# A change to a kernel

A Trainium2 kernel in raw Bass. Each change is traced through the code before it is run; then its result is given, and at the end why.

## The inputs

From the reference program:

~~~python
kernel_name = 'mk_flamingo_gated_d1_seqx_r2_d42bd2'
~~~

The reference program's inputs, by name, type and shape:

~~~text
x: float32 [8, 224, 512]
ctx_1024: float32 [8, 750, 512]
g_xattn: float32 [1]
g_ffn: float32 [1]
L0_xattn_Wq: float32 [512, 512]
L0_xattn_Wkv: float32 [512, 1024]
L0_xattn_Wout: float32 [512, 512]
L0_xattn_gm: float32 [512]
L0_xattn_bm: float32 [512]
L0_xattn_gl: float32 [512]
L0_xattn_bl: float32 [512]
L0_ffn_W_fc: float32 [2048, 512]
L0_ffn_W_proj: float32 [512, 2048]
~~~

## The kernel

This version passes the check below. Parts that the changes do not touch are left out, as marked.

~~~python
from contextlib import ExitStack
import concourse.bass as bass
from concourse import mybir
F32 = mybir.dt.float32
F32R = mybir.dt.float32r
BF16 = mybir.dt.bfloat16
ALU = mybir.AluOpType
ACT = mybir.ActivationFunctionType
AX = mybir.AxisListType
P = 128
EPS = 1e-5
LOWEST = -3.0e38
BETA = 0.9
THRESHOLD = 1.0
STEPS = 5
def flamingo_block(nc, x, ctx_in, g_xattn, g_ffn, Wq, Wkv, Wout, gm, bm, gl, bl, WfcT, WprojT, out):
    B, L, D = x.shape
    T = ctx_in.shape[1]
    F = WfcT.shape[1]
    DH = 64
    HEADS = D // DH
    DC = D // P
    LT = L // 2
    CTX_TILES = 6
    CT = T // CTX_TILES
    TILES = CTX_TILES + 2
    KEYS = T + L
# ... lines 28 to 33 stand in the diff
    ROWS = [CT] * CTX_TILES + [LT] * 2
    AT = [t * CT for t in range(CTX_TILES)] + [T, T + LT]
    STEPS_S = TILES // 2
    COPIES = 2 * STEPS_S
    FOLDS = 2 * (STEPS_S - 1)
    VF = 6
    VL = TILES - VF
    GROUP_AT = [0, 4 * CT, KEYS]
    PASSES = ((0, 0), (0, 1), (1, 0))
    TG = 512
    GROUPS = -(-B * L // TG)
    LAST_TG = B * L - (GROUPS - 1) * TG
    FC = F // P
    assert CT * CTX_TILES == T and CT <= P and HALF <= 512 and D == 512
    assert 0 < LAST_TG <= TG // 2 and DC == 4 and LAST_TG % P == 0 and GROUPS == 4
    TOK = [TG, TG, LAST_TG, TG]
    NT = [n // P for n in TOK]
    T0 = [sum(NT[:g]) for g in range(GROUPS + 1)]
    FINAL = GROUPS - 1
    UNITS = [(0, 0, TG, 0), (1, 0, TG, 1), (2, 0, TG, 2), (3, 0, TG // 2, 3), (3, TG // 2, TG // 2, 0)]
    MOMENTS = [11, 11, 8]
    SMALL = TOK.index(LAST_TG)
    x_flat = x.rearrange("b l d -> (b l) d")
    out_flat = out.rearrange("b l d -> (b l) d")
    x1_dram = nc.dram_tensor("x1_scratch", (B * L, D), F32, kind="Internal").ap()
    keep = ExitStack()
    with keep:
        def sb(stack, name, shape, dt=F32):
            return stack.enter_context(nc.sbuf_tensor(name, shape, dt))
        def sem(name):
            return keep.enter_context(nc.semaphore(name))
        ident = sb(keep, "ident", [P, P])
        ident_b = sb(keep, "ident_b", [P, P], BF16)
        ones = sb(keep, "ones", [P, DH])
        gate_in = sb(keep, "gate_in", [P, 2])
        gate = sb(keep, "gate", [P, 2])
        halfneg = sb(keep, "halfneg", [P, TILES])
        bn = sb(keep, "bn", [P, TILES, 6])
        mv = sb(keep, "mv", [P, TILES, 2])
# ... lines 73 to 79 stand in the diff
        vectors = sb(keep, "vectors", [4 * DC, P])
        gain = sb(keep, "gain", [P, 4, DC])
        shift = sb(keep, "shift", [P, 3, DC, 2])
        dshift = sb(keep, "dshift", [P, DC])
        score = keep.enter_context(nc.psum_tensor("score", [P, 4, 512], F32))
        work = [keep.enter_context(nc.psum_tensor(f"work{i}", [P, 512], F32)) for i in range(2)]
        maxes = keep.enter_context(nc.psum_tensor("maxes", [P, 512], F32))
        heads_out = keep.enter_context(nc.psum_tensor("heads_out", [P, 512], F32))
        a = ExitStack()
        offsets = sb(a, "offsets", [P, 2, DC, 2 * P], F32R)
        xin = sb(a, "xin", [P, TILES, D])
        wq = sb(a, "wq", [P, 2, DC, D], F32R)
        wk = sb(a, "wk", [P, 2, DC, D], F32R)
        wv = sb(a, "wv", [P, 2, DC, D], F32R)
        xT = sb(a, "xT", [P, 2, DC, KEYS + 2 * XO], F32R)
# ... lines 95 to 101 stand in the diff
        mx = sb(a, "mx", [P, 2, L])
        dsum = sb(a, "dsum", [P, 4, L])
        on32 = sb(a, "on32", [P, L])
        oT = sb(a, "oT", [P, 2, PAIRS, L], F32R)
        wo = sb(a, "wo", [P, 2, DC, D], F32R)
        xres = sb(a, "xres", [P, 2, D])
        a.close()
        bb = ExitStack()
        zt = sb(bb, "zt", [P, 4, D])
        zT = sb(bb, "zT", [P, 2, DC, TG], F32R)
        wf = sb(bb, "wf", [P, 2, FC, DC * P], F32R)
        neuron = sb(bb, "neuron", [P, 2 * DC * TG])
        relu = sb(bb, "relu", [P, 2, TG])
        h32 = sb(bb, "h32", [P, 2, TG])
        hT = sb(bb, "hT", [P, 3, 2, TG], F32R)
        wp = sb(bb, "wp", [P, 2, FC, D], F32R)
        fin = sb(bb, "fin", [P, 4, D])
        spikes = sb(bb, "spikes", [P, DC * TG], BF16)
        ysmall = sb(bb, "ysmall", [P, DC * LAST_TG])
        bb.close()
        UPS = 6
        LAG = 2
        SLOTS = 8
        PIECES = [("up", j) for j in range(UPS)] + [("down", j) for j in range(UPS - LAG)]
        for j in range(UPS, FC):
            PIECES += [("up", j), ("down", j - LAG)]
        PIECES += [("down", j) for j in range(FC - LAG, FC)]
        AHEAD = 2 * UPS + 2
        def with_neurons(j):
            at = AHEAD + 2 * (j - UPS)
            return range(at, min(at + 2, len(PIECES)))
# ... lines 133 to 139 left out
        def z_bank(g, i):
            return score[:, i, :] if g == 0 else (work[0], work[1], maxes, heads_out)[i][:, :]
        def spike_bank(n):
            return (maxes, heads_out)[n % 2][:, 0:D // 2].bitcast(BF16)
# ... lines 144 to 160 left out
        def out_bank(b, i):
            return (heads_out, maxes)[i][:, :] if isinstance(b, int) else work[i][:, :]
        def up_bank(j):
            return work[j % 2]
        ident_ready = sem("ident_ready")
# ... lines 166 to 183 left out
        pair_in = [sem(f"pair_in{i}") for i in range(TILES // 2)]
        ends_in = [sem(f"ends_in{i}") for i in range(2)]
        pad_ready = sem("pad_ready")
        first_ve = sem("first_ve")
        first_root = sem("first_root")
        first_rstd = sem("first_rstd")
        ln_act = sem("ln_act")
        ln_pool = sem("ln_pool")
        ends_hi = sem("ends_hi")
        first_shift = sem("first_shift")
        late_shift = sem("late_shift")
        x_in = [sem(f"x_in{i}") for i in range(TILES)]
        bn_done = sem("bn_done")
        mv_done = sem("mv_done")
        ve_done = sem("ve_done")
        rstd_done = sem("rstd_done")
        root_done = sem("root_done")
        ln_done = sem("ln_done")
        tr_done = sem("tr_done")
        xhi_done = sem("xhi_done")
        xlo_done = sem("xlo_done")
        kq_mm = sem("kq_mm")
        kq_hi = sem("kq_hi")
        kq_done = sem("kq_done")
        v_mm = sem("v_mm")
        v_done = sem("v_done")
        v_lat = sem("v_lat")
        s_mm = sem("s_mm")
# ... lines 212 to 217 stand in the diff
        sub_done = sem("sub_done")
        exp_done = sem("exp_done")
        dchain = sem("dchain")
        dsum_done = sem("dsum_done")
        last_sum = sem("last_sum")
        pv_mm = sem("pv_mm")
        pv_done = sem("pv_done")
        rden_done = sem("rden_done")
        on_done = sem("on_done")
        ohi_done = sem("ohi_done")
        o_done = sem("o_done")
        wo_mm = sem("wo_mm")
        x1_done = [sem(f"x1_done{i}") for i in range(2)]
        res_in = [sem(f"res_in{i}") for i in range(2)]
        x1_out = [sem(f"x1_out{i}") for i in range(2)]
        fw_in = [sem(f"fw_in{i}") for i in range(SLOTS)]
        fw_hi = sem("fw_hi")
        fw_lo = sem("fw_lo")
        zt_in = sem("zt_in")
        fin_in = sem("fin_in")
        g_bn = sem("g_bn")
        g_mv = sem("g_mv")
        g_ve = sem("g_ve")
        g_rstd = sem("g_rstd")
        g_root = sem("g_root")
        z_done = sem("z_done")
        zt_mm = sem("zt_mm")
        z_hi = sem("z_hi")
# ... lines 246 to 261 left out
        block = keep.enter_context(nc.Block())
        def tile_src(b, t):
            if t < CTX_TILES:
                return ctx_in[b, AT[t]:AT[t] + CT, :]
            return x[b, (t - CTX_TILES) * LT:(t - CTX_TILES + 1) * LT, :]
        EVEN = 112
        def first_tiles(lo, hi):
            return ctx_in[0, lo * CT:hi * CT, :].rearrange("(t r) d -> r t d", r=CT)
        LN_ACT = (0, 2, 5, 7)
        LN_POOL = (1, 3, 4, 6)
        bm_columns = gain[:, 1, :].rearrange("p (k o) -> p k o", o=1).to_broadcast([P, DC, P - LT])
        end_columns = gain[:, 1::2, :].rearrange("p v k -> p k v")
        ENDS = (slice(0, XO), slice(XO + KEYS, KEYS + 2 * XO))
# ... lines 275 to 285 left out
        def _(sp):
            def load_tile(b, t):
                sp.dma_start(xin[0:ROWS[t], t, :], tile_src(b, t)).then_inc(x_in[t], 16)
            def load_residual(b, i):
                sp.dma_start(xres[0:LT, i, :], x[b, i * LT:(i + 1) * LT, :]).then_inc(res_in[i], 16)
# ... lines 291 to 295 left out
            def residual(b, last):
                for i in range(2):
                    sp.wait_ge(x1_done[i], b + 2)
                    rows = x1_dram.rearrange("(b i r) d -> b i r d", b=B, i=2)[b, i]
                    sp.dma_start(rows, xres[0:LT, i, :]).then_inc(x1_out[i], 16)
# ... lines 301 to 303 left out
            def load_weight(i, w, at):
                sp.dma_start(at, w.rearrange("(k p) n -> p k n", p=P)).then_inc(w_in[i], 16)
            def first_pair(i):
                if i < CTX_TILES // 2:
                    src = first_tiles(2 * i, 2 * i + 2)[0:EVEN]
                else:
                    src = x[0].rearrange("(t r) d -> r t d", r=LT)
# ... lines 311 to 313 left out
            for i in range(2):
                sp.dma_start(staged[0][:, 2 * i:2 * i + 2, :],
                             Wkv[2 * i * P:2 * (i + 1) * P, 0:D].rearrange("(k p) n -> p k n", p=P)).then_inc(wk_in[i], 16)
# ... lines 317 to 320 left out
            load_weight(2, Wkv[:, D:2 * D], staged[2])
# ... lines 322 to 342 left out
            def store_units():
# ... lines 344 to 349 left out
                for i in range(2):
                    two = slice(2 * i, 2 * i + 2)
                    sp.wait_ge(fin_done, T0[FINAL] + DC + i)
                    sp.dma_start(rows[:, two, cut:D], fin[:, two, cut:D]).then_inc(fin_out, 16)
# ... lines 354 to 366 left out
            sp.wait_ge(s_mm, (NA * PAIRS - 1) * STEPS_S)
# ... lines 368 to 385 left out
        def _(pe):
            def product(bank, lhs, rhs, chunks, passes=PASSES):
                n = 0
                for i, j in passes:
                    for k in range(chunks):
                        mm = pe.matmul(bank, lhs(i, k), rhs(j, k), start=(n == 0),
                                       stop=(n == len(passes) * chunks - 1))
                        n += 1
                return mm
            def transposes(b, g, first=False):
                pe.wait_ge(ln_done, (b - 1) * TILES + 4 * (g + 1))
                for k in range(DC):
                    if g == 1:
                        pe.wait_ge(xlo_done, b * 2 * DC + (k + 1))
                    elif not first:
                        pe.wait_ge(top_done, b * PAIRS * FOLDS - FOLDS - (2 if k < 2 else 0))
                    for t in range(4 * g, 4 * g + 4):
                        at = AT[t] - GROUP_AT[g]
                        mm = pe.transpose(score[:, k, at:at + ROWS[t]], xin[0:ROWS[t], t, k * P:(k + 1) * P],
                                          ident[0:ROWS[t], 0:ROWS[t]])
                    mm.then_inc(tr_done, 1)
            def keys_queries(b, c, us=range(3), first=False):
                cols = slice(c * P, (c + 1) * P)
                for u in us:
# ... lines 410 to 423 left out
                    ends = XO if with_shift(c, u, first) else 0
                    lo, hi = ((XO - ends, XO + HALF), (XO + HALF, XO + KEYS), (XO + T, XO + KEYS + ends))[u]
                    product(bank[:, 0:hi - lo], lambda i, k: (wk if u < 2 else wq)[:, i, k, cols],
                            lambda i, k: xT[:, i, k, lo:hi], DC).then_inc(kq_mm, 1)
            def values(b, t):
# ... lines 429 to 434 left out
                    pe.wait_ge(v_done, b * VF + (t - 1))
                elif t == 6:
                    pe.wait_ge(v_done, b * VF + 6)
                else:
                    pe.wait_ge(kq_done, b * 12 + 9)
                product(value_bank(t)[0:ROWS[t], :], lambda i, k: xT[:, i, k, XO + AT[t]:XO + AT[t] + ROWS[t]],
                        lambda i, k: wv[:, i, k, :], DC).then_inc(v_mm, 1)
            def scores(b, p, half, first=False, last=False):
                s = p % 2
                pe.wait_ge(kq_done, b * 12 + (3 * p + 3))
                n = b * PAIRS + p
                for k in (2 * half, 2 * half + 1):
                    if k >= 2:
                        pe.wait_ge(*((s_copied, n * COPIES + 2) if k == 2 else (top_done, n * FOLDS + 2)))
                    elif p == 3 and last:
                        pe.wait_ge(z_lo, 2 * k + 2)
                    elif p == 3:
                        pe.wait_ge(xlo_done, b * 2 * DC + (3 * DC + 2 * k + 2))
                    elif first:
                        pe.wait_ge(xlo_done, DC + 2 * k + 2)
                    else:
                        pe.wait_ge(top_done, n * FOLDS - (2 if k == 0 else 0))
                    for t in (2 * k, 2 * k + 1):
                        for n_, (i, j) in enumerate(PASSES):
                            for e in range(2):
                                rows = slice(e * DH, (e + 1) * DH)
                                mm = pe.matmul(score[0:ROWS[t], 2 * (k % 2) + e, t % 2 * L:(t % 2 + 1) * L],
                                               kst[rows, s, i, AT[t]:AT[t] + ROWS[t]], qst[rows, s, j, :],
# ... lines 463 to 484 stand in the diff
                    pe.wait_ge(on_done, b * PAIRS + p)
                pe.wait_ge(exp_done, b * HEADS + (2 * p + 2))
                for t in range(TILES):
                    if t >= VF:
                        pe.wait_ge(v_lat, b * VL + (t - VF + 1))
                    for e in range(2):
                        h = 2 * p + e
                        mm = pe.matmul(bank[e * DH:(e + 1) * DH, 0:L], vals[0:ROWS[t], t, h * DH:(h + 1) * DH],
                                       probs[0:ROWS[t], h % 4, t * L:(t + 1) * L],
                                       start=(t == 0), stop=(t == TILES - 1))
                mm.then_inc(pv_mm, 1)
            def totals(b, p, bank=heads_out):
                if bank is heads_out:
                    pe.wait_ge(dsum_done, b * PAIRS + (p + 1))
                else:
                    pe.wait_ge(last_sum, 4)
                for e in range(2):
                    mm = pe.matmul(bank[e * DH:(e + 1) * DH, L:2 * L], ones[0:CT, :],
                                   dsum[0:CT, (2 * p + e) % 4, :], start=True, stop=True)
                mm.then_inc(pv_done, 1)
            def out_projection(b, last):
                pe.wait_ge(o_done, b * PAIRS + PAIRS)
                for i in range(2):
                    if not last:
                        pe.wait_ge(v_done, b * VF + (VF + i + 3))
                    product(out_bank(b, i)[0:LT, :], lambda m, p: oT[:, m, p, i * LT:(i + 1) * LT],
                            lambda k, p: wo[:, k, p, :], PAIRS).then_inc(wo_mm, 1)
            def group_transpose(g, i):
                pe.wait_ge(z_done, T0[g] + (i + 1))
                bank = z_bank(g, i)
                for k in range(DC):
                    mm = pe.transpose(bank[:, k * P:(k + 1) * P], zt[:, i, k * P:(k + 1) * P], ident[:, :])
                mm.then_inc(zt_mm, 1)
            def up(g, j, lo=0, hi=len(PASSES)):
# ... lines 519 to 528 left out
                for m in range(lo, hi):
                    w, a_ = PASSES[m]
                    for k in range(DC):
                        mm = pe.matmul(up_bank(j)[:, 0:n], wf[:, w, j, k * P:(k + 1) * P], zT[:, a_, k, 0:n],
                                       start=(m == 0 and k == 0), stop=(m == len(PASSES) - 1 and k == DC - 1))
                if hi == len(PASSES):
                    mm.then_inc(up_mm, 1)
            def down(g, j, ds=range(DC)):
# ... lines 537 to 541 left out
                for d in ds:
                    for m, (w, a_) in enumerate(PASSES):
                        mm = pe.matmul(score[:, d, 0:n], wp[:, w, j, d * P:(d + 1) * P], h_part(g, j, a_)[:, 0:n],
                                       start=(j == 0 and m == 0), stop=(j == FC - 1 and m == 2))
                    if j == FC - 1:
                        mm.then_inc(y_mm, 1)
                    elif d == DC - 1:
                        mm.then_inc(down_mm, 1)
# ... lines 550 to 595 left out
            def last_batch(b):
# ... lines 597 to 609 left out
                for i in range(4):
                    pe.wait_ge(top_done, (b * PAIRS + 2) * FOLDS + (4 if i < 2 else 6))
# ... lines 612 to 629 left out
                attend(b, 3, maxes)
                totals(b, 3, maxes)
                up(0, 5)
                pe.wait_ge(top_done, NA * PAIRS * FOLDS)
# ... lines 634 to 637 left out
            def row_product(w, at, ready):
                product(heads_out[:, :], lambda i, k: offsets[:, i, k, at:at + P], lambda i, k: w[:, i, k, :], DC,
                        passes=((0, 0), (1, 0), (0, 1))).then_inc(ready, 1)
            def row_columns(ready, done):
                pe.wait_ge(ready, 1)
                for c in range(DC):
                    mm = pe.transpose(maxes[:, c * P:(c + 1) * P], vrow[:, c * P:(c + 1) * P], ident[:, :])
                mm.then_inc(done, 1)
            def first_transposes(*ts):
                for t in ts:
# ... lines 648 to 652 left out
                    at = AT[t] - GROUP_AT[g]
                    for k in range(DC):
                        if g == 1 and t == 4:
                            pe.wait_ge(xlo_done, k + 1)
                        mm = pe.transpose(score[:, k, at:at + ROWS[t]], xin[0:ROWS[t], t, k * P:(k + 1) * P],
                                          ident[0:ROWS[t], 0:ROWS[t]])
                        if t == 4 * g + 3:
                            mm.then_inc(tr_done, 1)
            def warm(n):
                for i in range(n):
                    pe.transpose(maxes[:, i % DC * P:(i % DC + 1) * P], ident[:, :], ident[:, :])
# ... lines 664 to 666 left out
            pe.transpose(heads_out[:, 0:4 * DC], vectors[:, :], ident[0:4 * DC, 0:4 * DC]).then_inc(vec_mm, 1)
# ... lines 668 to 707 left out
            def last_down(at, n, bank, back, after):
# ... lines 709 to 711 left out
                for j in range(FC):
                    for m, (w, a_) in enumerate(PASSES):
                        mm = pe.matmul(score[:, bank, 0:n], wp[:, w, j, d * P:(d + 1) * P],
                                       h_part(FINAL, j, a_)[:, at:at + n],
                                       start=(j == 0 and m == 0), stop=(j == FC - 1 and m == 2))
                    if j == FC - 1:
                        mm.then_inc(y_mm, 1)
                    if j == after:
                        unit_back(back)
            def spikes_back(g, *tiles):
# ... lines 722 to 725 left out
                for i in tiles:
# ... lines 727 to 729 left out
                    for k in range(DC):
                        mm = pe.transpose(bank[:, k * P:(k + 1) * P], spikes[:, k * n + i * P:k * n + (i + 1) * P],
                                          ident_b[:, :])
                    mm.then_inc(spkT_mm, 1)
            def unit_back(u):
                d, at, n, _ = UNITS[u]
                pe.wait_ge(spk_done, FINAL * 2 + (u + 1))
                pe.wait_ge(fin_done, T0[FINAL] + u - 1)
                last = spikes[:, d * TG + at:d * TG + at + n]
                bank = spike_bank(T0[FINAL] + u) if u == 0 else (maxes, heads_out)[(T0[FINAL] + u) % 2]
                if u > 0:
                    pe.wait_ge(step_spk, 4 * u)
                for i in range(n // P):
                    tile = slice(i * P, (i + 1) * P)
                    if u == 0:
                        mm = pe.transpose(bank[:, tile], last[:, tile], ident_b[:, :])
                    else:
                        for k in range(5):
                            mm = pe.matmul(bank[:, tile], step_spikes(u)[:, k, tile] if k < 4 else last[:, tile],
                                           ident_b[:, :], start=(k == 0), stop=(k == 4))
                mm.then_inc(spkT_mm, 1)
# ... lines 751 to 812 left out
        def _(act):
            def copy_scores(b, p, *steps, first=False):
                if not first and steps[0] == 0:
                    act.wait_ge(pv_mm, b * PAIRS + (p - 1))
                    act.wait_ge(dsum_done, b * PAIRS + (p - 1))
                for k in steps:
                    act.wait_ge(s_mm, (b * PAIRS + p) * STEPS_S + (k + 1))
                    r = ROWS[2 * k]
                    for e in range(2):
                        act.activation(probs[0:r, (2 * p + e) % 4, 2 * k * L:(2 * k + 2) * L],
                                       score[0:r, 2 * (k % 2) + e, 0:2 * L], ACT.Copy).then_inc(s_copied, 1)
            def exponentials(b, h):
                act.wait_ge(sub_done, b * HEADS + (h + 1))
                act.activation(probs[0:CT, h % 4, 0:CTX_TILES * L], probs[0:CT, h % 4, 0:CTX_TILES * L], ACT.Exp)
                act.activation(probs[0:LT, h % 4, CTX_TILES * L:], probs[0:LT, h % 4, CTX_TILES * L:],
                               ACT.Exp).then_inc(exp_done, 1)
            def kq_hi_parts(b, c, *us, first=False):
                s = c % 2
                if not first or c == 2:
                    act.wait_ge(s_mm, b * PAIRS * STEPS_S + (c - 1) * STEPS_S)
                for u in us:
                    act.wait_ge(kq_mm, b * 12 + (kq_index(c, u, first) + 1))
                    bank = kq_bank(c, u, first)
                    ends = XO if with_shift(c, u, first) else 0
                    if ends:
                        done = first_shift if first else late_shift
                        n = FIRST_SHIFTS.index((c, u)) + 1 if first else b * 3 + (LATE_SHIFTS.index((c, u)) + 1)
                        at = 0 if u == 0 else L
                        act.activation(shift[:, u // 2, c, :], bank[:, at:at + ends], ACT.Copy).then_inc(done, 1)
# ... lines 842 to 850 left out
                    else:
                        act.activation(qst[:, s, 0, :], bank[:, 0:L], ACT.Identity,
# ... lines 853 to 868 left out
            def copy_values(b, *ts):
                act.wait_ge(pv_mm, b * PAIRS)
# ... lines 871 to 873 left out
            def hi_chunks(b, g, *ks):
                for k in ks:
# ... lines 876 to 879 left out
                    if g == 0:
                        act.activation(xT[:, 0, k, XO:XO + 4 * CT], score[:, k, 0:4 * CT], ACT.Copy,
                                       scale=gain[:, 0, k:k + 1]).then_inc(xhi_done, 1)
                    else:
                        act.activation(xT[:, 0, k, XO + 4 * CT:XO + T], score[:, k, 0:2 * CT], ACT.Copy,
                                       scale=gain[:, 0, k:k + 1])
                        act.activation(xT[:, 0, k, XO + T:XO + KEYS], score[:, k, 2 * CT:2 * CT + L], ACT.Copy,
                                       scale=gain[:, 2, k:k + 1]).then_inc(xhi_done, 1)
            def heads_hi(b, p):
                act.wait_ge(on_done, b * PAIRS + (p + 1))
# ... lines 890 to 920 left out
            def squares(g, j):
# ... lines 922 to 930 left out
            def last_batch(b):
# ... lines 932 to 955 left out
                squares(0, 0)
# ... lines 957 to 959 left out
                squares(0, 1)
# ... lines 961 to 963 left out
                squares(0, 2)
                relus(0, 4)
                act.wait_ge(pv_done, NA * PAIRS)
# ... lines 967 to 970 left out
                squares(0, 3)
                relus(0, 5)
                split_weights(10, 11)
                squares(0, 4)
                split_weights(12, 13)
                squares(0, 5)
# ... lines 977 to 1036 left out
            act.dma_start(xin[EVEN:CT, 0:4, :], first_tiles(0, 4)[EVEN:CT]).then_inc(ends_in[0], 16)
            for i, v in enumerate((gm, bm, gl, bl)):
                act.dma_start(vectors[i * DC:(i + 1) * DC, :],
                              v.rearrange("(k p) -> k p", p=P)).then_inc(vec_in, 16)
            act.dma_start(xin[EVEN:CT, 4:CTX_TILES, :], first_tiles(4, CTX_TILES)[EVEN:CT]).then_inc(ends_in[1], 16)
            act.wait_ge(const_ready, 4)
            act.activation(gate[:, 0:1], halfneg[:, 0:1], ACT.Copy)
            act.wait_ge(vec_mm, 1)
            act.activation(gain[:, :, :], heads_out[:, 0:4 * DC].rearrange("p (v k) -> p v k", v=4),
                           ACT.Copy).then_inc(gain_ready, 1)
            act.wait_ge(gain_ready, 1)
            for end in ENDS:
                act.activation(xT[:, 0, :, end], end_columns, ACT.Copy).then_inc(ends_hi, 1)
            act.activation(offsets[:, 0, :, LT:P], bm_columns, ACT.Copy).then_inc(shift_hi, 1)
            first_norm(0)
            split_hi(0, wk, 0, 1)
            first_norm(2)
            split_hi(0, wk, 2, 3)
            hi_chunks(0, 0, 0, 1, 2, 3)
            first_norm(5)
            first_norm(7)
            split_hi(1, wq, 0, 1)
            hi_chunks(0, 1, 0, 1, 2, 3)
            kq_hi_parts(0, 0, 0, first=True)
            split_hi(1, wq, 2, 3)
            kq_hi_parts(0, 1, 0, first=True)
            act.wait_ge(dshift_done, 1)
            act.activation(offsets[:, 0, :, 0:LT], dshift[:, :].rearrange("p (k o) -> p k o", o=1)
                           .to_broadcast([P, DC, LT]), ACT.Copy).then_inc(shift_hi, 1)
# ... lines 1066 to 1072 stand in the diff
            kq_hi_parts(0, 2, 0, first=True)
            split_hi(3, wo, 0, 1, 2, 3)
            kq_hi_parts(0, 2, 1, first=True)
            take_row(v_row_mm, v_row)
            act.wait_ge(small_in, 32)
            act.activation(gate[:, :], gate_in[:, :], ACT.Tanh).then_inc(gate_half, 1)
            act.wait_ge(w_lo[2], DC)
            act.wait_ge(w_lo[3], DC)
            copy_values(0, 0)
            act.wait_ge(v_shift_mm, 1)
            act.activation(shift[:, 2, :, 0:1], maxes[:, :].rearrange("p (c r) -> p c r", c=DC)[:, :, LT:LT + 1],
                           ACT.Copy).then_inc(v_shift, 1)
            copy_values(0, 1)
            copy_scores(0, 1, 0, 1, first=True)
            copy_values(0, 2)
            exponentials(0, 0)
            copy_scores(0, 1, 2, 3, first=True)
            act.wait_ge(v_shift, 1)
            with act.Fori(0, NA - 1) as b:
                batch(b)
            last_batch(NA - 1)
            def take_y(g):
                n = TOK[g]
                if g != SMALL:
                    act.wait_ge(spk_done, g * 2)
                act.wait_ge(fw_lo, len(PIECES))
                for d in range(DC):
                    act.wait_ge(y_mm, g * DC + (d + 1))
                    act.activation(y_at(g)[:, d * n:(d + 1) * n], score[:, d, 0:n], ACT.Copy).then_inc(y_done, 1)
            def group(g):
                for j in range(UPS if g == 0 else 0, FC):
# ... lines 1104 to 1106 left out
                    squares(g, j)
# ... lines 1108 to 1115 left out
            def final_group():
                for j in range(FC):
                    relus(FINAL, j)
                    squares(FINAL, j)
                act.wait_ge(spk_done, FINAL * 2)
                for u, (d, at, n, bank) in enumerate(UNITS):
                    y = neuron[:, d * TG + at:d * TG + at + n]
                    act.wait_ge(y_mm, FINAL * DC + (u + 1))
                    act.activation(y, score[:, bank, 0:n], ACT.Copy).then_inc(y_done, 1)
                    if u == 0:
                        continue
                    if u > 2:
                        act.wait_ge(spkT_mm, T0[FINAL] + u - 1)
                    for k in range(4):
                        if k == 0:
                            act.wait_ge(y_done, FINAL * DC + (u + 1))
                        else:
                            act.wait_ge(lif, FINAL * LIF_OPS + 12 + 8 * (u - 1) + 2 * k)
                        act.wait_ge(step_spk, max(4 * (u - 1) + k - 1, 0))
                        act.activation(relu[:, k % 2, 0:n], y if k == 0 else mem_at(u, k - 1), ACT.Relu,
                                       bias=eps[:, 2:3], scale=1.0 if k == 0 else -1.0).then_inc(over, 1)
                        act.wait_ge(over, 4 * (u - 1) + k + 1)
                        act.activation(step_spikes(u)[:, k, :], relu[:, k % 2, 0:n], ACT.Sign).then_inc(step_spk, 1)
            for g in range(FINAL):
                group(g)
            final_group()
        @block.vector
        def _(dve):
            def folds(b, p, *steps):
                n = (b * PAIRS + p) * FOLDS
                for k in steps:
                    dve.wait_ge(s_copied, (b * PAIRS + p) * COPIES + (2 * k + 2))
                    r = ROWS[2 * k]
                    for e in range(2):
                        other = probs[0:r, (2 * p + e) % 4, 0:2 * L] if k == 1 else top[0:r, e, :]
                        if k > 1:
                            dve.wait_ge(top_done, n + (2 * k - 3 + e))
# ... lines 1153 to 1172 stand in the diff
                for u in us:
                    bank = kq_bank(c, u, first)
                    dve.wait_ge(kq_hi, b * 12 + (kq_index(c, u, first) + 1))
                    if u < 2:
                        parts = ((0, HALF, 0),) if u == 0 else ((HALF, T, 0), (T, KEYS, 1))
                        at = parts[0][0] - (XO if u == 0 and with_shift(c, u, first) else 0)
                        for lo, hi, v in parts:
                            ins = dve.scalar_tensor_tensor(kst[:, s, 1, lo:hi], bank[:, lo - at:hi - at],
                                                           shift[:, 0, c, v:v + 1], kst[:, s, 0, lo:hi].bitcast(F32),
                                                           ALU.add, ALU.subtract)
                        ins.then_inc(kq_done, 1)
                    else:
                        dve.scalar_tensor_tensor(qst[:, s, 1, :], bank[:, 0:L], shift[:, 1, c, 1:2],
                                                 qst[:, s, 0, :].bitcast(F32),
                                                 ALU.add, ALU.subtract).then_inc(kq_done, 1)
            def latent_values(b, t):
                dve.wait_ge(pv_mm, b * PAIRS)
                dve.wait_ge(v_mm, b * TILES + (t + 1))
                dve.tensor_tensor(vals[0:LT, t, :], value_bank(t)[0:LT, :], vrow[0:LT, :],
                                  ALU.add).then_inc(v_lat, 1)
            def last_sums(b):
                v = probs[:, 2:4, :]
                dve.wait_ge(exp_done, b * HEADS + HEADS)
                dve.tensor_tensor(top[0:CT], v[0:CT, :, 0:2 * L], v[0:CT, :, 2 * L:4 * L], ALU.add).then_inc(last_sum, 1)
                dve.wait_ge(last_sum, 1)
                dve.tensor_tensor(top[0:CT], top[0:CT], v[0:CT, :, 4 * L:6 * L], ALU.add).then_inc(last_sum, 1)
                dve.wait_ge(last_sum, 2)
                dve.tensor_tensor(top[0:LT], top[0:LT], v[0:LT, :, 6 * L:8 * L], ALU.add).then_inc(last_sum, 1)
                dve.wait_ge(last_sum, 3)
                dve.tensor_tensor(dsum[0:CT, 2:4, :], top[0:CT, :, 0:L], top[0:CT, :, L:2 * L],
                                  ALU.add).then_inc(last_sum, 1)
            def normalise(b, p, bank=heads_out):
                dve.wait_ge(pv_done, b * PAIRS + (p + 1))
                n = b * PAIRS + p
                if p > 0:
                    dve.wait_ge(o_done, n)
                dve.reciprocal(on32[:, :], bank[:, L:2 * L]).then_inc(rden_done, 1)
                dve.wait_ge(rden_done, n + 1)
                dve.tensor_tensor(on32[:, :], bank[:, 0:L], on32[:, :], ALU.mult).then_inc(on_done, 1)
            def heads_lo(b, p):
                dve.wait_ge(ohi_done, b * PAIRS + (p + 1))
# ... lines 1214 to 1243 left out
            def lo_chunks(b, g):
                for k in range(DC):
                    dve.wait_ge(xhi_done, b * 2 * DC + (g * DC + k + 1))
                    parts = ((0, 4 * CT, 0),) if g == 0 else ((4 * CT, T, 0), (T, KEYS, 2))
                    at = GROUP_AT[g]
                    for lo, hi, v in parts:
                        ins = dve.scalar_tensor_tensor(xT[:, 1, k, XO + lo:XO + hi], score[:, k, lo - at:hi - at],
                                                       gain[:, v, k:k + 1],
                                                       xT[:, 0, k, XO + lo:XO + hi].bitcast(F32),
                                                       ALU.mult, ALU.subtract)
                    ins.then_inc(xlo_done, 1)
            def gated_residual(b, i):
                dve.wait_ge(wo_mm, b * 2 + (i + 1))
                dve.wait_ge(res_in[i], b * 16 + 16)
                dve.scalar_tensor_tensor(xres[0:LT, i, :], out_bank(b, i)[0:LT, :], gate[0:LT, 0:1],
                                         xres[0:LT, i, :], ALU.mult, ALU.add).then_inc(x1_done[i], 1)
# ... lines 1260 to 1285 left out
            def last_batch(b):
# ... lines 1287 to 1323 left out
                normalise(b, 3, maxes)
# ... lines 1325 to 1366 left out
                query_maxima(b, 3)
                kq_lo_parts(b + 1, 1, 1, 2)
                subtract(b, 6)
                subtract(b, 7)
                folds(b + 1, 0, 1)
                normalise(b, 2)
                folds(b + 1, 0, 2)
                kq_lo_parts(b + 1, 2, 0)
                heads_lo(b, 2)
                kq_lo_parts(b + 1, 2, 1)
                folds(b + 1, 0, 3)
                maxima(b + 1, 0)
                query_maxima(b + 1, 0)
                normalise(b, 3)
                subtract(b + 1, 0)
                folds(b + 1, 1, 1)
                heads_lo(b, 3)
                subtract(b + 1, 1)
                folds(b + 1, 1, 2)
                gated_residual(b, 0)
                folds(b + 1, 1, 3)
                maxima(b + 1, 1)
                gated_residual(b, 1)
            def split_lo(i, w, *ks):
                for k in ks:
                    dve.wait_ge(w_hi, i * DC + (k + 1))
                    dve.scalar_tensor_tensor(w[:, 1, k, :], staged[i][:, k, :], QSCALE if i == 1 else 1.0,
                                             w[:, 0, k, :].bitcast(F32), ALU.mult, ALU.subtract).then_inc(w_lo[i], 1)
# ... lines 1395 to 1400 stand in the diff
            dve.wait_ge(const_ready, 4)
            for i in range(2):
                dve.tensor_copy(tick[:, 1 + i:2 + i], halfneg[:, 0:1]).then_inc(x1_done[i], 1)
            first_statistics(0)
            first_statistics(1)
            dve.wait_ge(gain_ready, 1)
            for i, end in enumerate(ENDS):
                dve.wait_ge(ends_hi, i + 1)
                dve.tensor_tensor(xT[:, 1, :, end], end_columns, xT[:, 0, :, end].bitcast(F32), ALU.subtract)
            dve.tensor_tensor(dshift[:, :], gain[:, 3, :], gain[:, 1, :], ALU.subtract).then_inc(dshift_done, 1)
            split_lo(0, wk, 0, 1)
            first_statistics(2)
            first_statistics(3)
            lo_chunks(0, 0)
            split_lo(1, wq, 0, 1)
            lo_chunks(0, 1)
            kq_lo_parts(0, 0, 0, first=True)
            split_lo(1, wq, 2, 3)
            kq_lo_parts(0, 1, 0, first=True)
            dve.wait_ge(shift_hi, 2)
            dve.tensor_tensor(offsets[:, 1, :, LT:P], bm_columns, offsets[:, 0, :, LT:P].bitcast(F32), ALU.subtract)
            dve.wait_ge(dshift_done, 1)
            dve.tensor_tensor(offsets[:, 1, :, 0:LT], dshift[:, :].rearrange("p (k o) -> p k o", o=1)
                              .to_broadcast([P, DC, LT]), offsets[:, 0, :, 0:LT].bitcast(F32),
                              ALU.subtract).then_inc(dshift_done, 1)
            kq_lo_parts(0, 0, 1, 2, first=True)
            kq_lo_parts(0, 1, 1, first=True)
            folds(0, 0, 1)
# ... lines 1429 to 1447 left out
            def neuron_step(g, u, k):
                if g < FINAL:
                    n = DC * TOK[g] // 2
                    at, cur_at = u * n, 2 * n
                else:
                    d, off, n, _ = UNITS[u]
                    at, cur_at = d * TG + off, DC * TG
                y = y_at(g)[:, at:at + n]
                cur = neuron[:, cur_at:cur_at + n]
                nxt = neuron[:, cur_at + n:cur_at + 2 * n]
                s = spikes[:, at:at + n]
# ... lines 1459 to 1478 left out
            def unit_step(u, k):
                d, off, n, _ = UNITS[u]
                at = d * TG + off
                y = neuron[:, at:at + n]
# ... lines 1483 to 1497 left out
                elif k == 8:
                    ins = dve.tensor_scalar(spikes[:, at:at + n], mem_at(u, 3), -THRESHOLD, None, ALU.is_lt)
# ... lines 1500 to 1517 left out
            def finish_unit(u):
                d, at, n, _ = UNITS[u]
                dve.wait_ge(fin_in, FINAL * 16 + 16)
                dve.wait_ge(spkT_mm, T0[FINAL] + (u + 1))
                f = fin[:, at // P:(at + n) // P, d * P:(d + 1) * P]
                bank = spike_bank(T0[FINAL] + u) if u == 0 else (maxes, heads_out)[(T0[FINAL] + u) % 2]
# ... lines 1524 to 1581 left out
        def _(pool):
            def denominators(b, p):
                at = 2 * p % 4
                total = dsum[:, at:at + 2, :]
                tile = lambda t: probs[0:ROWS[t], at:at + 2, t * L:(t + 1) * L]
                n = (b * PAIRS + p) * (TILES - 2)
                pool.wait_ge(exp_done, b * HEADS + (2 * p + 2))
                pool.tensor_tensor(total[0:CT], tile(0), tile(1), ALU.add).then_inc(dchain, 1)
                for t in range(2, TILES):
                    pool.wait_ge(dchain, n + (t - 1))
                    pool.tensor_tensor(total[0:ROWS[t]], total[0:ROWS[t]], tile(t),
                                       ALU.add).then_inc(dchain if t < TILES - 1 else dsum_done, 1)
            def inverse_root(ready, n, done, lo, hi):
                pool.wait_ge(ready, n)
                pool.tensor_tensor(rstd[:, lo:hi], ve[:, lo:hi], halfneg[:, lo:hi], ALU.pow).then_inc(done, 1)
            def layer_norm_root(b, g):
                inverse_root(ve_done, (b - 1) * 2 + (g + 1), root_done, 4 * g, 4 * g + 4)
                pool.wait_ge(root_done, (b - 1) * 2 + (g + 1))
                pool.tensor_tensor(nmr[:, 4 * g:4 * g + 4], nmu[:, 4 * g:4 * g + 4], rstd[:, 4 * g:4 * g + 4],
                                   ALU.mult).then_inc(rstd_done, 1)
            def group_root(g):
                inverse_root(g_ve, g + 1, g_root, 0, 4)
                pool.wait_ge(g_root, g + 1)
                pool.tensor_tensor(nmr[:, 0:4], nmu[:, 0:4], rstd[:, 0:4], ALU.mult).then_inc(g_rstd, 1)
            def batch(b, last):
                denominators(b, 0)
                if not last:
                    layer_norm_root(b + 1, 0)
                    layer_norm_root(b + 1, 1)
                else:
                    group_root(0)
                for p in range(1, PAIRS - 1 if last else PAIRS):
                    denominators(b, p)
            pool.memset(ident[:, :], 0.0).then_inc(ident_ready, 1)
            pool.memset(ident_b[:, :], 0.0).then_inc(ident_ready, 1)
            pool.wait_ge(ident_ready, 2)
            for m in (ident, ident_b):
# ... lines 1619 to 1626 stand in the diff
                inverse_root(first_ve, i + 1, first_root, 2 * i, 2 * i + 2)
                pool.wait_ge(first_root, i + 1)
                pool.tensor_tensor(nmr[:, two], nmu[:, two], rstd[:, two], ALU.mult).then_inc(first_rstd, 1)
            def first_norm(t):
                r = ROWS[t]
                pool.wait_ge(first_rstd, t // 2 + 1)
                pool.tensor_scalar(xin[0:r, t, :], xin[0:r, t, :], rstd[0:r, t:t + 1], nmr[0:r, t:t + 1],
                                   ALU.mult, ALU.add).then_inc(ln_pool, 1)
            def split_lo(i, w, *ks):
                for k in ks:
                    pool.wait_ge(w_hi, i * DC + (k + 1))
                    pool.tensor_tensor(w[:, 1, k, :], staged[i][:, k, :], w[:, 0, k, :].bitcast(F32),
                                       ALU.subtract).then_inc(w_lo[i], 1)
            first_root_of(0)
            first_norm(1)
            first_root_of(1)
            first_norm(3)
            split_lo(0, wk, 2, 3)
            first_root_of(2)
            first_root_of(3)
            first_norm(4)
            first_norm(6)
            split_lo(2, wv, 0, 1, 2, 3)
            split_lo(3, wo, 0, 1, 2, 3)
            with pool.Fori(0, NA - 1) as b:
                batch(b, False)
            batch(NA - 1, True)
            for g in range(1, GROUPS):
# ... lines 1655 to 1680 left out
~~~

## The check

Each version is built for the chip and then run in the instruction-level simulator with its race detector on. The run must end, and the outputs must be finite and agree with the reference within bounds. A version can fail by a data race, a semaphore race, a deadlock, NaN or inf, wrong values, a read of memory that it has not written, or a refusal by the build. The simulator fills memory that was never written with NaN and refuses most reads of bytes that still belong to an earlier tile.

## Change 1, to the kernel above

~~~diff
--- before.py
+++ after.py
@@ -28,6 +28,8 @@
     HALF = (KEYS // 2 + 1) // 2 * 2
     XO = 2
     PAIRS = HEADS // 2
+    SQ = 32
+    QB = 2 * L // SQ
     QSCALE = float(DH) ** 0.5
     VOFF = 96
     HP = P // 2
@@ -73,7 +75,7 @@
         ve = sb(keep, "ve", [P, TILES])
         rstd = sb(keep, "rstd", [P, TILES])
         tick = sb(keep, "tick", [P, 3])
-        qmax = sb(keep, "qmax", [P, 4])
+        rmax = sb(keep, "rmax", [P, QB])
         eps = sb(keep, "eps", [P, 3])
         nmu = sb(keep, "nmu", [P, TILES])
         nmr = sb(keep, "nmr", [P, TILES])
@@ -95,7 +97,8 @@
         kst = sb(a, "kst", [P, 2, 2, KEYS], F32R)
         qst = sb(a, "qst", [P, 2, 2, L], F32R)
         vrow = sb(a, "vrow", [P, D])
-        sb(a, "spare2", [P, 4 * L - D - 16 * XO])
+        sb(a, "spare2", [P, 4 * L - D - 16 * XO - P])
+        qmax = sb(a, "qmax", [P, P])
         top = sb(a, "top", [P, 2, 2 * L])
         vals = sb(a, "vals", [P, TILES, D])
         probs = sb(a, "probs", [P, 4, TILES * L])
@@ -212,6 +215,9 @@
         s_copied = sem("s_copied")
         top_done = sem("top_done")
         mx_done = sem("mx_done")
+        mxs_done = sem("mxs_done")
+        rmax_done = sem("rmax_done")
+        mrow_done = sem("mrow_done")
         mxT_mm = sem("mxT_mm")
         qmax_done = sem("qmax_done")
         mxb_mm = sem("mxb_mm")
@@ -463,22 +469,11 @@
                                                start=(n_ == 0), stop=(n_ == 2))
                     mm.then_inc(s_mm, 1)
             def max_transposes(b, p):
-                pe.wait_ge(sub_done, b * HEADS + 2 * p)
-                for e in range(2):
-                    pe.wait_ge(mx_done, b * HEADS + (2 * p + e + 1))
-                    for i in range(2):
-                        at = (2 * e + i) * P
-                        mm = pe.transpose(maxes[0:LT, at:at + CT], mx[0:CT, e, i * LT:(i + 1) * LT],
-                                          ident[0:CT, 0:CT])
-                mm.then_inc(mxT_mm, 1)
+                pe.wait_ge(rmax_done, b * PAIRS + (p + 1))
+                pe.transpose(maxes[0:QB, 0:P], rmax[:, :], ident[:, :]).then_inc(mxT_mm, 1)
             def max_rows(b, p):
                 pe.wait_ge(qmax_done, b * PAIRS + (p + 1))
-                for e in range(2):
-                    for i in range(2):
-                        n = 2 * e + i
-                        mm = pe.transpose(maxes[0:CT, n * LT:(n + 1) * LT],
-                                          qmax[0:LT, n:n + 1].to_broadcast([LT, CT]), ident[0:LT, 0:LT])
-                mm.then_inc(mxb_mm, 1)
+                pe.transpose(maxes[:, 3 * P:4 * P], qmax[:, :], ident[:, :]).then_inc(mxb_mm, 1)
             def attend(b, p, bank=heads_out):
                 pe.wait_ge(v_done, b * VF + VF)
                 if bank is heads_out:
@@ -1066,7 +1061,7 @@
             kq_hi_parts(0, 0, 1, 2, first=True)
             split_hi(2, wv, 0, 1, 2, 3)
             kq_hi_parts(0, 1, 1, first=True)
-            act.wait_ge(pad_ready, 1)
+            act.wait_ge(pad_ready, 2)
             copy_scores(0, 0, 0, 1, first=True)
             kq_hi_parts(0, 1, 2, first=True)
             copy_scores(0, 0, 2, 3, first=True)
@@ -1153,20 +1148,31 @@
                         dve.tensor_tensor(top[0:r, e, :], score[0:r, 2 * (k % 2) + e, 0:2 * L], other,
                                           ALU.max).then_inc(top_done, 1)
             def maxima(b, p):
-                n = (b * PAIRS + p) * FOLDS
-                for e in range(2):
-                    dve.wait_ge(top_done, n + (5 + e))
-                    dve.tensor_tensor(mx[0:CT, e, :], top[0:CT, e, 0:L], top[0:CT, e, L:2 * L],
-                                      ALU.max).then_inc(mx_done, 1)
+                n = b * PAIRS + p
+                squares = maxes[:, 0:2 * L]
+                dve.wait_ge(top_done, n * FOLDS + FOLDS)
+                dve.tensor_tensor(mx[:, :, :], top[:, :, 0:L], top[:, :, L:2 * L], ALU.max).then_inc(mx_done, 1)
+                dve.wait_ge(mx_done, n + 1)
+                dve.transpose(squares, mx[:, :, :].rearrange("p e l -> p (e l)")).then_inc(mxs_done, 1)
+                dve.wait_ge(mxs_done, n + 1)
+                dve.tensor_reduce(rmax[:, :], squares.rearrange("p (j a) -> p j a", a=SQ), AX.X,
+                                  ALU.max).then_inc(rmax_done, 1)
             def query_maxima(b, p):
                 dve.wait_ge(mxT_mm, b * PAIRS + (p + 1))
-                dve.tensor_reduce(qmax[0:LT, :], maxes[0:LT, :].rearrange("p (j r) -> p j r", r=P)[:, :, 0:CT],
-                                  AX.X, ALU.max).then_inc(qmax_done, 1)
+                four = maxes[0:QB, 0:P].rearrange("p (o i a) -> p o a i", o=1, a=SQ).to_broadcast([QB, P // SQ, SQ, P // SQ])
+                dve.tensor_reduce(qmax[0:QB, :].rearrange("p (o a) -> p o a", a=SQ), four, AX.X,
+                                  ALU.max).then_inc(qmax_done, 1)
+            def row_maxima(b, p):
+                dve.wait_ge(mxb_mm, b * PAIRS + (p + 1))
+                row = maxes[:, 3 * P:3 * P + QB].rearrange("p (j o) -> p j o", o=1).to_broadcast([P, QB, SQ])
+                dve.transpose(mx[:, :, :].rearrange("p e (j a) -> p (e j) a", a=SQ), row).then_inc(mrow_done, 1)
             def subtract(b, h):
-                dve.wait_ge(mxb_mm, b * PAIRS + (h // 2 + 1))
+                if h % 2 == 0:
+                    row_maxima(b, h // 2)
+                    dve.wait_ge(mrow_done, b * PAIRS + (h // 2 + 1))
                 e = h % 2
                 v = probs[0:CT, h % 4, :].rearrange("p (t l) -> p t l", t=TILES)
-                row = maxes[0:CT, e * L:(e + 1) * L].rearrange("p (o l) -> p o l", o=1)
+                row = mx[0:CT, e, :].rearrange("p (o l) -> p o l", o=1)
                 dve.tensor_tensor(v, v, row.to_broadcast([CT, TILES, L]), ALU.subtract).then_inc(sub_done, 1)
             def kq_lo_parts(b, c, *us, first=False):
                 s = c % 2
@@ -1395,6 +1401,7 @@
             dve.memset(ones[:, :], 1.0).then_inc(const_ready, 1)
             dve.memset(halfneg[:, :], -0.5).then_inc(const_ready, 1)
             dve.memset(mv[:, :, :], 1.0).then_inc(const_ready, 1)
+            dve.memset(qmax[:, :], 0.0)
             dve.memset(eps[:, 0:1], EPS)
             dve.memset(eps[:, 2:3], -THRESHOLD)
             dve.memset(eps[:, 1:2], EPS * EPS).then_inc(const_ready, 1)
@@ -1619,8 +1626,10 @@
                 pool.affine_select(out=m[:, :], in_=m[:, :], compare_op=ALU.not_equal, fill=1.0, base=0,
                                    pattern=[[-1, P]], channel_multiplier=1).then_inc(ident_ready, 1)
             pool.wait_ge(ident_ready, 4)
+            pool.memset(top[CT // 32 * 32:P, :, :], LOWEST).then_inc(pad_ready, 1)
+            pool.wait_ge(pad_ready, 1)
             pool.memset(probs[64:P, :, CTX_TILES * L:], LOWEST).then_inc(pad_ready, 1)
-            pool.wait_ge(pad_ready, 1)
+            pool.wait_ge(pad_ready, 2)
             pool.wait_ge(const_ready, 4)
             def first_root_of(i):
                 two = slice(2 * i, 2 * i + 2)
~~~

### Trace

1. Hunks in order.
 - Constants SQ=32 and QB=2L/32.
 - `qmax` leaves `keep`; `rmax` [P,QB] takes its place.
 - `spare2` shrinks by P and a new `qmax` [P,P] follows it in stack `a`.
 - New semaphores `mxs_done`, `rmax_done`, `mrow_done`.
 - PE `max_transposes` and `max_rows` become one transpose each, into `maxes[0:QB,0:P]` and `maxes[:,3P:4P]`. The waits on `sub_done` and `mx_done` go.
 - ScalarE waits `pad_ready` 2.
 - VectorE `maxima`, `query_maxima`, new `row_maxima`, and `subtract`, which now reads `mx`.
 - VectorE memset of `qmax`.
 - Pool memset of `top[CT//32*32:P]`.

2. Shapes. GROUPS == 4, and LAST_TG is 128 or 256, so B*L is 1664 or 1792. `spare2` needs 4L-672 >= 0, so L >= 168, and LT < 128 because column LT of a 128-wide chunk is read. That leaves L=208 (B=8) or L=224 (B=8). The new view `"p e (j a) -> p (e j) a", a=SQ` needs L divisible by 32. L=224 divides (7 blocks per head, QB=14); 208 would be refused. The kernel's lines alone do not give L; the input list does: x is [8, 224, 512]. A rough sum of stack `a`, with L=224 and CT about 120, ends near 52192 floats, close beside stack `bb`'s 52224 (FC=16), which suits 224. The trace continues with 224, LT=112, and 112 < CT <= 128 from `EVEN`.

3. Space. `spare2` has 4*224-544-128 = 224 columns, and `qmax` takes the 128 removed. Every later offset within `a` is unchanged. `keep` trades 4 floats for 14. By a rough sum with CT=125 (T is 750 in the input list) stack `a` is about 210200 bytes, more than `bb`'s 208896, and the printed `keep` tensors are a little over 2 KiB, so the sum is near 212500 against about 212,800; 40 bytes more do not decide it.

4. Arithmetic of `maxima`. `mx` is [128,2,224], the max of the two halves of `top`. The block transpose gives squares[32r+i, 32c+j] = mx[32r+j, 32c+i]. Reducing over a gives rmax[32r+i, c], the max over quadrant r of column 32c+i. PE turns that into maxes[c, 32r+i]. `four` puts the quadrant index innermost, so the reduce yields the column max at [c, i], repeated four times by the zero-step dim. Output [14,4,32] matches. PE's second transpose gives maxes[32o+i, 384+c] = colmax(32c+i). `row_maxima` broadcasts column c over 32 and transposes blocks: mx[32o+i, 32c+j] = maxes[32o+j, 384+c] = colmax(32c+j). Every partition gets the row, and `subtract` reads `mx[0:CT, e, :]`. Head e=1 starts at block 7, so no block straddles the heads. The values are right.

5. Unwritten rows? `maxima` now reads all of `top`. Folds write `top[0:CT]` at k=1 and 2, `top[0:LT]` at k=3. Rows CT..127 come from Pool's memset starting at 96. Can that memset land over a fold of rows 96..CT? Pool raises `pad_ready` 1, waits, then raises it to 2 after the `probs` pad. ScalarE waits 2 before `copy_scores(0,0,0,1)`, and folds wait `s_copied`. Ordered. `last_sums` writes only up to CT. Quadrant 3 holds real rows 96..CT-1, so LOWEST never wins.

6. `qmax` rows 14..127 are read by PE. The VectorE memset precedes in queue the reduce that raises `qmax_done`, and later VectorE instructions carry the waited increments. Zeros keep the other outputs finite.

7. Semaphores. FOLDS=6. Pair 0 waits `top_done` 6, `mx_done` 1, `mxs_done` 1; a middle pair b=1,p=2 has n=6 and waits 42, 7, 7; the last pair n=4B-1 waits 4B on each. PE waits `rmax_done` b*4+p+1; `mrow_done` counts once per even h. Each has one source, so the increments and waits agree. The same-engine read-after-writes (mx to transpose, squares to reduce, mx row to subtract) each carry a wait, as the Trainium skill's VectorE page requires.

8. Removed `sub_done` wait: can PE overwrite `maxes` while a row is in use? The row now lives in `mx`, and PE's first write for pair p follows `rmax_done`, later in VectorE's queue. `maxes[:,384:512]` overlaps squares' last 64 columns, but PE writes it after `qmax_done`, when the squares were already reduced. Closed.

9. Reuse of `mx`. `maxima(p+1)` must follow `subtract(2p+1)`. The printed tail runs `subtract(b,7)`, `maxima(b+1,0)`, `subtract(b+1,0)`, `subtract(b+1,1)`, `maxima(b+1,1)`: good. Middle pairs are left out. `rmax` and `qmax` reuse is held by `mxT_mm` and `mxb_mm`.

10. Operands. The VectorE transposes write or read fp32 PSUM with one input each, which the PSUM rules permit. The Trainium skill does not say whether the builder accepts a broadcast 3-D input to the VectorE transpose; the hardware works on 32x32 blocks, which this shape respects.

11. New PSUM writer: VectorE writes `maxes[:,0:448]` and waits only on its own work. Who else uses that bank? `gated_residual(b,1)` stands after `maxima(b+1,1)`, but in the loop b is not an int, so `out_bank` is `work[i]`. The last batch uses `maxes` for `out_bank(NA-1,1)` and for `attend(b,3,maxes)`, which come after pair 3's exponentials. Both are clear.

12. The prologue: `row_columns` fills `maxes` by PE and ScalarE reads column LT into `shift` after `v_shift_mm`. `maxima(0,1)` needs `copy_scores(0,1,...)`, queued on ScalarE behind that read, so it is ordered. `maxima(0,0)` needs only `copy_scores(0,0,2,3)`, queued earlier. If PE runs `row_columns` before `max_transposes(0,0)`, nothing printed orders it against squares; if after `subtract(0,1)`, it is safe. Those PE and VectorE lines are left out, as is `kq_bank` for the first batch.

13. Aliases in `bb`: by the rough sum `qmax` sits in the same piece as the start of `top`, and `top` stays live until `last_sums`, after `qmax`'s last read. `mx` stays live until `subtract(7)`; it lies under `wp` piece 7 or 8 of the lo half, beside `probs`, which is used longer.

14. Weighing: arithmetic, counts, padding and reuse hold. The riskiest new access is VectorE's write of squares into `maxes` in the first batch; for pair 1 the `s_copied` wait behind the `v_shift` read closes it, for pair 0 only unseen lines could. A pass is the likelier forecast, with a PSUM race there as the main alternative and a builder refusal third.

Verdict before the run: it passes the check (chance of passing: 66 in 100).

### Result

The version passed the check. It also gave the right result on a Trainium2 chip.

## Why change 1 passed

A near version failed with a data race:

~~~text
RaceCondition: Serialization hazard (Pool instruction with Q7 core 0 writing SBUF partitions 96-111 then Pool instruction with Q7 core 2 writing SBUF partitions 96-111): the earlier instruction is Pool instruction #10 and engine Pool is only synchronized with Pool instructions through #9 when the current instruction issues; two Q7 cores both reading, or both writing, the same 16 SBUF partitions at the same time can corrupt data and hang the Pool engine (seen on trn2 hardware). Make the Pool engine wait for the earlier instruction's completion before it issues the current one.
Earlier instruction:
[cut]
~~~

From that version to this one:

~~~diff
--- before.py
+++ after.py
@@ -1628,4 +1628,5 @@
             pool.wait_ge(ident_ready, 4)
             pool.memset(top[CT // 32 * 32:P, :, :], LOWEST).then_inc(pad_ready, 1)
+            pool.wait_ge(pad_ready, 1)
             pool.memset(probs[64:P, :, CTX_TILES * L:], LOWEST).then_inc(pad_ready, 1)
             pool.wait_ge(pad_ready, 2)
~~~

The easiest place to break is the new pair of Pool memsets. `top[CT // 32 * 32:P, :, :]` starts at partition 96 (the message's range agrees with a CT above 112 and below 128; the kernel prints no check of this, but its loads of `xin[EVEN:CT, ...]` with EVEN = 112 suggest the lower bound). `probs[64:P, :, CTX_TILES * L:]` starts at 64.

Q7 cores are counted from the operand's start partition. In the `top` memset, core 0 therefore writes 96-111 and core 1 writes 112-127. In the `probs` memset, cores 0 to 3 write 64-79, 80-95, 96-111 and 112-127. Partitions 96-111 thus pass from core 0 to core 2, the pair the message names. The bytes are in different buffers, so this is a hazard of cores on the same partitions, not a byte overlap.

The Trainium skill's GPSIMD page says that consecutive Pool instructions are not a barrier between cores. The message supplies the stricter rule, covering two writers of the same 16 partitions. The near version had no wait between the memsets, and the message says Pool was synchronised only through #9 when the later one issued. Here `pool.wait_ge(pad_ready, 1)` stands between them. It can be met only by the first memset's increment, since the second one issues after it. `pool.wait_ge(pad_ready, 2)` then covers the second memset before later Pool work.

The trace in hindsight. Step 5 quotes the order that decides the case, "Pool raises `pad_ready` 1, waits", but uses it only to order the pad before the folds. It never compares the start partitions 96 and 64 or the Q7 cores, so the main hazard was passed by rather than closed.

One count in step 7 is false: the last pair, n = 4B-1, does not wait for 4B on each semaphore. It waits for 4B on `mx_done` and `mxs_done`, but for n * FOLDS + FOLDS = 24B on `top_done`. The code is right there, so the forecast does not change. Steps 9 and 12 rested on left-out lines (middle pairs; the order of `row_columns` against the first squares), and step 3's total and step 13's addresses on inferred shapes or a rough sum.

The pass settles for the simulator that no race was found in `maxes` in step 12's case, and that the build takes the broadcast transpose input of step 10 and the split by 32 of step 2. The chip run gave the right result, though one right run does not prove every order safe.

To carry over. When a change adds a Pool instruction beside another whose operand starts at a different partition, map the Q7 cores from each start partition and look for a completion wait between them, even if the buffers differ.
